# A change to a kernel

A Trainium2 kernel in Tile for eight cores. Each change is traced through the code before it is run; then its result is given, and at the end why.

## The inputs

From the reference program:

~~~python
kernel_name = 'mk_adaln_d1_jaxref_r8_ef8d47'
~~~

The reference program's inputs, by name, type and shape, before any split over the cores:

~~~text
L0_attn_x: bfloat16 [16, 256, 128]
L0_attn_inW_f: bfloat16 [512, 128]
L0_attn_convW_f: bfloat16 [256, 1, 4]
L0_attn_convB_f: bfloat16 [256]
L0_attn_xpW_f: bfloat16 [40, 256]
L0_attn_dtW_f: bfloat16 [256, 8]
L0_attn_dtB_f: bfloat16 [256]
L0_attn_Alog_f: bfloat16 [256, 16]
L0_attn_Dp_f: bfloat16 [256]
L0_attn_outW_f: bfloat16 [128, 256]
L0_attn_inW_b: bfloat16 [512, 128]
L0_attn_convW_b: bfloat16 [256, 1, 4]
L0_attn_convB_b: bfloat16 [256]
L0_attn_xpW_b: bfloat16 [40, 256]
L0_attn_dtW_b: bfloat16 [256, 8]
L0_attn_dtB_b: bfloat16 [256]
L0_attn_Alog_b: bfloat16 [256, 16]
L0_attn_Dp_b: bfloat16 [256]
L0_attn_outW_b: bfloat16 [128, 256]
L0_ffn_router_w: bfloat16 [8, 128]
L0_ffn_w1: bfloat16 [8, 128, 256]
L0_ffn_w2: bfloat16 [8, 256, 128]
L0_c: bfloat16 [16, 128]
L0_wmod: bfloat16 [128, 768]
~~~

## The kernel

This version passes the check below.

~~~python
from concourse import mybir
import concourse.bass as bass
AF = mybir.ActivationFunctionType
ALU = mybir.AluOpType
BF = mybir.dt.bfloat16
F32 = mybir.dt.float32
U32 = mybir.dt.uint32
def input_shard_spec():
    ax = ("core_a", "core_b", "hbm")
    return {"L0_attn_x": (ax, None, None), "L0_c": (ax, None)}
def kernel(tc, ins, outs):
    nc = tc.nc
    I = {k[3:]: v for k, v in ins.items()}
    out = outs[0]
    S = ("f", "b")
    W = lambda name, s: I[f"attn_{name}_{s}"]
    with tc.sbuf_pool(name="const", bufs=1) as cp, \
            tc.sbuf_pool(name="work", bufs=1) as wp, \
            tc.tile_pool(name="scratch", bufs=1, space=bass.MemoryType.DRAM) as dp, \
            tc.tile_pool(name="psum", bufs=2, space=bass.MemoryType.PSUM) as pp:
        def big(name):
            return pp.tile([128, 1024], F32, name=name, tag="big")
        def acc(name):
            return pp.tile([128, 512], F32, name=name, tag="acc")
        def misc(name):
            return pp.tile([128, 512], F32, name=name, tag="misc")
        def k1(shape, dt, name):
            return wp.tile(shape, dt, name=name, tag="k1", bufs=14)
        with tc.manual_schedule():
            body(nc, tc, I, S, W, out, cp, wp, dp, big, acc, misc, k1)
def body(nc, tc, I, S, W, out, cp, wp, dp, big, acc, misc, k1):
    crow = cp.tile([2, 128], BF, name="crow")
    rowsA = cp.tile([4, 128], BF, name="rowsA")
    rowsB = cp.tile([8, 128], BF, name="rowsB")
    x_sb = cp.tile([128, 4, 128], BF, name="x_sb")
    cw = cp.tile([128, 4, 4], BF, name="cw")
    wmod = cp.tile([128, 768], BF, name="wmod")
    al = cp.tile([128, 4, 16], BF, name="al")
    w1 = cp.tile([128, 8, 256], BF, name="w1")
    w2 = cp.tile([128, 16, 128], BF, name="w2")
    rw = cp.tile([8, 128], BF, name="rw")
    inw, xpn, dtn, own = {}, {}, {}, {}
    for s in S:
        inw[s] = k1([128, 4, 128], BF, f"inw_{s}")
        xpn[s] = cp.tile([40, 256], BF, name=f"xpn_{s}")
        dtn[s] = cp.tile([128, 2, 8], BF, name=f"dtn_{s}")
        own[s] = cp.tile([128, 256], BF, name=f"own_{s}")
    def ld_cw(eng, i):
        eng.dma_start(out=cw[:, 2 * i:2 * i + 2, :],
                      in_=W("convW", S[i])[:, :, :].rearrange("(c p) o k -> p c (o k)", p=128))
    def ld_row(eng, t, r, ap):
        eng.dma_start(out=t[r:r + 2, :], in_=ap.rearrange("(c p) -> c p", c=2))
    def ld_inw(s):
        nc.sync.dma_start(out=inw[s][:], in_=W("inW", s)[:, :].rearrange("(c p) d -> p c d", p=128))
    def ld_small(i):
        s = S[i]
        nc.sync.dma_start(out=xpn[s][:], in_=W("xpW", s)[:, :])
        nc.sync.dma_start(out=dtn[s][:], in_=W("dtW", s)[:, :].rearrange("(c p) r -> p c r", p=128))
        nc.sync.dma_start(out=al[:, 2 * i:2 * i + 2, :], in_=W("Alog", s)[:, :].rearrange("(c p) n -> p c n", p=128))
    nc.sync.dma_start(out=x_sb[:].rearrange("p (b j) d -> p b (j d)", b=2),
                      in_=I["attn_x"][:, :, :].rearrange("b (p j) d -> p b (j d)", j=2))
    nc.sync.dma_start(out=crow[:], in_=I["c"][:, :])
    ld_cw(nc.sync, 0)
    ld_inw("f")
    nc.sync.dma_start(out=wmod[:], in_=I["wmod"][:, :])
    ld_small(0)
    ld_inw("b")
    ld_cw(nc.sync, 1)
    ld_small(1)
    for r, (nm, s) in enumerate((("convB", "b"), ("dtB", "b"), ("Dp", "f"), ("Dp", "b"))):
        ld_row(nc.sync, rowsB, 2 * r, W(nm, s)[:])
    for s in S:
        nc.sync.dma_start(out=own[s][:], in_=W("outW", s)[:, :])
    nc.sync.dma_start(out=rw[:], in_=I["ffn_router_w"][:, :])
    ones = cp.tile([128, 128], F32, name="ones")
    nc.vector.memset(ones[:], 1.0)
    ident = cp.tile([128, 128], BF, name="ident")
    identf = cp.tile([128, 128], F32, name="identf")
    for t in (ident, identf):
        nc.gpsimd.affine_select(t[:], ones[:], pattern=[[1, 128]], compare_op=ALU.is_equal,
                                fill=0.0, base=0, channel_multiplier=-1)
    ld_row(nc.gpsimd, rowsA, 0, W("convB", "f")[:])
    ld_row(nc.gpsimd, rowsA, 2, W("dtB", "f")[:])
    warm = cp.tile([128, 512], BF, name="warm")
    nc.vector.memset(warm[:], 0.0)
    hpad = cp.tile([128, 2, 262], BF, name="hpad")
    nc.vector.memset(hpad[:, :, 0:3], 0.0)
    nc.vector.memset(hpad[:, :, 259:262], 0.0)
    nhalf = cp.tile([128, 4], F32, name="nhalf")
    nc.vector.memset(nhalf[:], -0.5)
    xpT, dtT = {}, {}
    for s in S:
        xpT[s] = cp.tile([128, 2, 48], BF, name=f"xpT_{s}")
        dtT[s] = cp.tile([8, 256], BF, name=f"dtT_{s}")
        nc.vector.memset(xpT[s][:, :, 24:32], 0.0)
    pw = big("ps_warm")
    psm = pw[:, 512:536]
    def warmup(n, w=512):
        for _ in range(n):
            nc.tensor.matmul(pw[:, 0:w], lhsT=warm[:, 0:128], rhs=warm[:, 0:w], start=True, stop=True)
    warmup(5)
    diagc = {0: None, 1: None}
    for i in range(2):
        diagc[i] = wp.tile([128, 2, 4, 128], BF, name=f"diagc{i}", tag="k2", bufs=2)
    def mk_diagc(i, cs):
        for c in cs:
            nc.gpsimd.affine_select(diagc[i][:, c, :, :], cw[:, 2 * i + c, :].unsqueeze(2).to_broadcast([128, 4, 128]),
                                    pattern=[[0, 4], [1, 128]], compare_op=ALU.is_equal,
                                    fill=0.0, base=0, channel_multiplier=-1)
    csil = cp.tile([128, 2], F32, name="csil")
    ps = misc("ps_c")
    nc.tensor.matmul(ps[:, 0:2], lhsT=crow[:], rhs=ident[0:2, 0:2], start=True, stop=True)
    nc.scalar.activation(csil[:], ps[:, 0:2], AF.Silu)
    cwf = cp.tile([128, 4], F32, name="cwf")
    mk_diagc(0, (0,))
    st = wp.tile([128, 4, 6], F32, name="st")
    mv = wp.tile([128, 4, 2], F32, name="mv")
    ve = wp.tile([128, 4], F32, name="ve")
    rstd = wp.tile([128, 4], F32, name="rstd")
    cs3 = cp.tile([128, 3, 2], BF, name="cs3")
    cr = wp.tile([128, 2, 2], F32, name="cr")
    xh = wp.tile([128, 4, 128], BF, name="xh")
    def stat(j):
        nc.vector.bn_stats(st[:, j, :], x_sb[:, j, :])
    def aggr(j):
        nc.vector.bn_aggr(mv[:, j, :], st[:, j, :])
    def rstd_b(b):
        sl = slice(2 * b, 2 * b + 2)
        nc.vector.tensor_scalar_add(ve[:, sl], mv[:, sl, 1], 1e-5)
        nc.gpsimd.tensor_tensor(rstd[:, sl], ve[:, sl], nhalf[:, 0:2], ALU.pow)
    def ln_x(q):
        nc.vector.tensor_scalar(xh[:, q, :], x_sb[:, q, :], mv[:, q, 0:1], rstd[:, q:q + 1], ALU.subtract, ALU.mult)
    stat(0)
    stat(1)
    aggr(0)
    nc.vector.tensor_copy(cwf[:], cw[:, 1, :])
    for k in range(4):
        nc.scalar.activation(diagc[0][:, 1, k, :], ident[:], AF.Copy, scale=cwf[:, k:k + 1])
    aggr(1)
    nc.vector.tensor_copy(cs3[:, 0, :], csil[:])
    rstd_b(0)
    nc.vector.tensor_sub(cr[:, 0, :], csil[:], cs3[:, 0, :])
    stat(2)
    nc.vector.tensor_copy(cs3[:, 1, :], cr[:, 0, :])
    stat(3)
    nc.vector.tensor_sub(cr[:, 1, :], cr[:, 0, :], cs3[:, 1, :])
    aggr(2)
    nc.vector.tensor_copy(cs3[:, 2, :], cr[:, 1, :])
    ln_x(0)
    ln_x(1)
    aggr(3)
    rstd_b(1)
    mk_diagc(1, (0, 1))
    mod = cp.tile([128, 12], F32, name="mod")
    sc1 = cp.tile([128, 4], F32, name="sc1")
    sa = lambda b: mod[:, b:b + 1]
    sb = lambda b: mod[:, 6 + b:7 + b]
    def mod_mm(js):
        for j in js:
            for k in range(3):
                nc.tensor.matmul(psm[:, 2 * j:2 * j + 2], lhsT=wmod[:, 128 * j:128 * j + 128], rhs=cs3[:, k, :],
                                 start=(k == 0), stop=(k == 2))
    cxw, zw = {}, {}
    for s in S:
        cxw[s] = cp.tile([128, 2, 4, 128], BF, name=f"cxw_{s}")
        zw[s] = cp.tile([128, 256], BF, name=f"zw_{s}")
    def prep_conv(i, c, eng):
        s = S[i]
        ps = acc("ps_cx")
        nc.tensor.matmul(ps[:], lhsT=inw[s][:, c, :], rhs=diagc[i][:, c, :, :].rearrange("p k e -> p (k e)"),
                         start=True, stop=True)
        eng(cxw[s][:, c, :, :].rearrange("p k e -> p (k e)"), ps[:])
    def prep_z(s, eng, pool):
        ps = pool("ps_zw")
        for c in range(2):
            nc.tensor.matmul(ps[:, 128 * c:128 * c + 128], lhsT=inw[s][:, 2 + c, :], rhs=ident[:],
                             start=True, stop=True)
        eng(zw[s][:], ps[:, 0:256])
    def prep_small(i, eng, pool):
        s = S[i]
        ps = pool("ps_xp")
        for c in range(2):
            nc.tensor.matmul(ps[:, 40 * c:40 * c + 40], lhsT=xpn[s][:, 128 * c:128 * c + 128],
                             rhs=ident[0:40, 0:40], start=True, stop=True)
        for c in range(2):
            nc.tensor.matmul(ps[0:8, 128 + 128 * c:256 + 128 * c], lhsT=dtn[s][:, c, :], rhs=ident[:],
                             start=True, stop=True)
        pv = ps[:, 0:80].rearrange("p (c e) -> p c e", c=2)
        eng(xpT[s][:, :, 0:24], pv[:, :, 0:24])
        eng(xpT[s][:, :, 32:48], pv[:, :, 24:40])
        eng(dtT[s][:], ps[0:8, 128:384])
    def ln_T(b, ps):
        for j in range(2):
            nc.tensor.matmul(ps[:, 128 * j:128 * j + 128], lhsT=xh[:, 2 * b + j, :], rhs=ident[:], start=True, stop=True)
    def ln_h(b, ps):
        nc.vector.tensor_scalar(hpad[:, b, 3:259].rearrange("p (t j) -> p j t", j=2),
                                ps[:, 0:256].rearrange("p (j t) -> p j t", j=2),
                                sc1[:, b:b + 1], sa(b), ALU.mult, ALU.add)
    vecA = cp.tile([128, 4], F32, name="vecA")
    vecB = cp.tile([128, 8], F32, name="vecB")
    convB = lambda i, c: vecA[:, c:c + 1] if i == 0 else vecB[:, c:c + 1]
    dtB = lambda i, c: vecA[:, 2 + c:3 + c] if i == 0 else vecB[:, 2 + c:3 + c]
    Dp = lambda i, c: vecB[:, 4 + 2 * i + c:5 + 2 * i + c]
    warmup(2)
    prep_conv(0, 0, nc.scalar.copy)
    warmup(1)
    mod_mm((0, 1))
    ps0 = misc("ps_xT")
    ln_T(0, ps0)
    nc.vector.tensor_scalar_add(sc1[:, 0:2], psm[:, 2:4], 1.0)
    nc.vector.tensor_copy(mod[:, 0:2], psm[:, 0:2])
    ln_h(0, ps0)
    prep_conv(0, 1, nc.scalar.copy)
    psr = misc("ps_rowsA")
    nc.tensor.matmul(psr[:, 0:4], lhsT=rowsA[:], rhs=ident[0:4, 0:4], start=True, stop=True)
    nc.scalar.copy(vecA[:], psr[:, 0:4])
    warmup(1, 256)
    ln_x(2)
    ln_x(3)
    u, sz, delta, duT, dtt, dB, cbc, ct, Bt = {}, {}, {}, {}, {}, {}, {}, {}, {}
    for s in S:
        for c in range(2):
            u[s, c] = cp.tile([128, 512], BF, name=f"u_{s}{c}")
            delta[s, c] = cp.tile([128, 512], F32, name=f"delta_{s}{c}")
            sz[s, c] = cp.tile([128, 512], BF, name=f"sz_{s}{c}")
        dtt[s] = cp.tile([8, 512], BF, name=f"dtt_{s}")
        ct[s] = cp.tile([48, 512], BF, name=f"ct_{s}")
        Bt[s] = cp.tile([128, 4, 16], BF, name=f"Bt_{s}")
    def bsl(bs):
        return slice(256 * bs[0], 256 * bs[-1] + 256)
    def u_mm(i, c, bs, ps):
        s = S[i]
        for n, b in enumerate(bs):
            for k in range(4):
                o = k if s == "f" else 6 - k
                nc.tensor.matmul(ps[:, 256 * n:256 * n + 256], lhsT=cxw[s][:, c, k, :], rhs=hpad[:, b, o:o + 256],
                                 start=(k == 0), stop=(k == 3))
    def u_silu(i, c, bs, ps):
        nc.scalar.activation(u[S[i], c][:, bsl(bs)], ps[:, 0:256 * len(bs)], AF.Silu, bias=convB(i, c))
    def z_mm(s, c, ps):
        nc.tensor.matmul(ps[:], lhsT=zw[s][:, 128 * c:128 * c + 128], rhs=hpad[:, :, 3:259], start=True, stop=True)
    def z_silu(s, c, ps):
        nc.scalar.activation(sz[s, c][:], ps[:], AF.Silu)
    def dc_mm(s, bs, ps):
        for c in range(2):
            nc.tensor.matmul(ps[0:48, 0:256 * len(bs)], lhsT=xpT[s][:, c, :], rhs=u[s, c][:, bsl(bs)],
                             start=(c == 0), stop=(c == 1))
    def dtt_cp(s, bs, ps, eng):
        eng(dtt[s][:, bsl(bs)], ps[0:8, 0:256 * len(bs)])
    def ct_cp(s, bs, ps):
        nc.vector.tensor_copy(ct[s][32:48, bsl(bs)], ps[32:48, 0:256 * len(bs)])
    def c_bcast(s, b, split):
        cd = dp.tile([16, 256], BF, name=f"cd_{s}{b}")
        nc.sync.dma_start(out=cd[:], in_=ct[s][32:48, 256 * b:256 * b + 256])
        cbc[s, b] = cp.tile([128, 16, 256], BF, name=f"cbc_{s}{b}", tag="cbc", bufs=3)
        n = 16 // split
        for g in range(split):
            nc.sync.dma_start(out=cbc[s, b][:, n * g:n * g + n, :],
                              in_=cd[n * g:n * g + n, :].unsqueeze(0).to_broadcast([128, n, 256]))
    def B_mm(s, bs, ps):
        for b in bs:
            for k in range(2):
                q = 2 * b + k
                for c in range(2):
                    nc.tensor.matmul(ps[:, 16 * q:16 * q + 16], lhsT=u[s, c][:, 128 * q:128 * q + 128],
                                     rhs=xpT[s][:, c, 8:24], start=(c == 0), stop=(c == 1))
    def B_cp(s, bs, ps):
        q = slice(2 * bs[0], 2 * bs[-1] + 2)
        nc.vector.tensor_copy(Bt[s][:, q, :].rearrange("p a n -> p (a n)"), ps[:, 16 * q.start:16 * q.stop])
    def B_diag(s, b, split):
        for k in range(2):
            dB[s, 2 * b + k] = cp.tile([128, 16, 128], BF, name=f"dB_{s}{2 * b + k}", tag="dB", bufs=6)
        n = 16 // split
        for g in range(split):
            for k in range(2):
                nc.gpsimd.affine_select(dB[s, 2 * b + k][:, n * g:n * g + n, :],
                                        Bt[s][:, 2 * b + k, n * g:n * g + n].unsqueeze(2).to_broadcast([128, n, 128]),
                                        pattern=[[0, n], [1, 128]], compare_op=ALU.is_equal,
                                        fill=0.0, base=0, channel_multiplier=-1)
    def dt_mm(s, c, bs, ps):
        nc.tensor.matmul(ps[:, 0:256 * len(bs)], lhsT=dtT[s][:, 128 * c:128 * c + 128], rhs=dtt[s][:, bsl(bs)],
                         start=True, stop=True)
    def sp_act(i, c, bs, ps):
        nc.scalar.activation(delta[S[i], c][:, bsl(bs)], ps[:, 0:256 * len(bs)], AF.Softplus, bias=dtB(i, c))
    def du_mul(s, b):
        r = []
        for c in range(2):
            d = wp.tile([128, 256], BF, name=f"du{c}", tag=f"du{c}", bufs=2)
            nc.vector.tensor_mul(d[:], delta[s, c][:, 256 * b:256 * b + 256], u[s, c][:, 256 * b:256 * b + 256])
            r.append(d)
        return r
    def du_T(s, b, du, eng, ps):
        duT[s, b] = cp.tile([128, 2, 256], BF, name=f"duT_{s}{b}")
        for c in range(2):
            for k in range(2):
                nc.tensor.matmul(ps[:, 256 * k + 128 * c:256 * k + 128 * c + 128],
                                 lhsT=du[c][:, 128 * k:128 * k + 128], rhs=ident[:], start=True, stop=True)
        eng(duT[s, b][:].rearrange("p a d -> p (a d)"), ps[:])
    A = cp.tile([128, 4, 16], F32, name="A")
    def mk_A(i):
        ea = wp.tile([128, 32], F32, name=f"ea{i}")
        nc.scalar.activation(ea[:], al[:, 2 * i:2 * i + 2, :].rearrange("p a n -> p (a n)"), AF.Exp)
        nc.scalar.activation(A[:, 2 * i:2 * i + 2, :].rearrange("p a n -> p (a n)"), ea[:], AF.Copy, scale=-1.0)
    vcopy = nc.vector.tensor_copy
    psu = big("ps_u")
    for c in range(2):
        u_mm(0, c, (0,), psu[:, 512 * c:512 * c + 512])
        u_silu(0, c, (0,), psu[:, 512 * c:512 * c + 512])
        if c == 0:
            ps1 = misc("ps_xT")
            ln_T(1, ps1)
            ln_h(1, ps1)
    prep_small(0, vcopy, misc)
    prep_z("f", vcopy, misc)
    for c in range(2):
        ps = acc("ps_u")
        u_mm(0, c, (1,), ps)
        u_silu(0, c, (1,), ps)
    psr = misc("ps_rowsB")
    nc.tensor.matmul(psr[:, 0:8], lhsT=rowsB[:], rhs=ident[0:8, 0:8], start=True, stop=True)
    vcopy(vecB[:], psr[:, 0:8])
    psd0 = misc("ps_dc")
    dc_mm("f", (0,), psd0)
    dtt_cp("f", (0,), psd0, vcopy)
    for c in range(2):
        ps = acc("ps_z")
        z_mm("f", c, ps)
        z_silu("f", c, ps)
    psb = misc("ps_B")
    B_mm("f", (0,), psb)
    B_cp("f", (0,), psb)
    B_diag("f", 0, 4)
    ct_cp("f", (0,), psd0)
    c_bcast("f", 0, 4)
    psc = big("ps_cxb")
    for c in range(2):
        nc.tensor.matmul(psc[:, 512 * c:512 * c + 512], lhsT=inw["b"][:, c, :],
                         rhs=diagc[1][:, c, :, :].rearrange("p k e -> p (k e)"), start=True, stop=True)
    psd1 = misc("ps_dc")
    dc_mm("f", (1,), psd1)
    dtt_cp("f", (1,), psd1, vcopy)
    spd = [acc("ps_dt"), acc("ps_dt")]
    for b in range(2):
        for c in range(2):
            nc.tensor.matmul(spd[c][:, 256 * b:256 * b + 256], lhsT=dtT["f"][:, 128 * c:128 * c + 128],
                             rhs=dtt["f"][:, 256 * b:256 * b + 256], start=True, stop=True)
            nc.scalar.activation(delta["f", c][:, 256 * b:256 * b + 256], spd[c][:, 256 * b:256 * b + 256],
                                 AF.Softplus, bias=dtB(0, c))
    mod_mm((2, 3, 4, 5))
    vcopy(mod[:, 2:12], psm[:, 2:12])
    for c in range(2):
        vcopy(cxw["b"][:, c, :, :].rearrange("p k e -> p (k e)"), psc[:, 512 * c:512 * c + 512])
    psb = misc("ps_B")
    B_mm("f", (1,), psb)
    B_cp("f", (1,), psb)
    ct_cp("f", (1,), psd1)
    c_bcast("f", 1, 1)
    nc.sync.dma_start(out=w1[:], in_=I["ffn_w1"][:, :, :].rearrange("e d f -> d e f"))
    nc.sync.dma_start(out=w2[:], in_=I["ffn_w2"][:, :, :].rearrange("e (c p) d -> p (e c) d", p=128))
    mk_A(0)
    warmup(3)
    du = du_mul("f", 0)
    du_T("f", 0, du, vcopy, misc("ps_duT"))
    du = du_mul("f", 1)
    groups = [(i, c, g) for i in range(2) for c in range(2) for g in range(4)]
    SEQ = [(0, 0), (1, 0), (0, 1), (2, 0), (1, 1), (3, 0), (2, 1), (4, 0), (3, 1), (5, 0), (6, 0), (4, 1), (7, 0)]
    SEQ += [(q, 0) for q in range(8, 16)] + [(q, 1) for q in (5, 6, 7)] + [(q, 1) for q in range(8, 16)]
    ON_DVE = {1, 10, 16, 20, 31}
    NOW = {20, 31}
    dA, pbs, hs, hcs, yps, yg = {}, {}, {}, {}, {}, {}
    dgD = cp.tile([128, 4, 128], BF, name="dgD")
    halves = []
    def exps(q, bs, ks=range(4)):
        i, c, g = groups[q]
        s = S[i]
        if (q, bs[0]) not in dA:
            if len(bs) == 2:
                t = wp.tile([128, 2, 4, 256], F32, name="dA", tag="dA", bufs=6)
            else:
                if not halves:
                    p = wp.tile([128, 2, 4, 256], F32, name="dA", tag="dA", bufs=6)
                    halves.extend([p[:, 0:1, :, :], p[:, 1:2, :, :]])
                t = halves.pop(0)
            rc = 0 if s == "f" else 255
            nc.vector.memset(t[:, :, :, rc:rc + 1], 0.0)
            for n, b in enumerate(bs):
                dA[q, b] = t[:, n, :, :]
            dA["t", q, bs[0]] = t
        t = dA["t", q, bs[0]]
        lo = 1 if s == "f" else 0
        src = delta[s, c][:].rearrange("p (b t) -> p b t", b=2)
        for k in ks:
            nc.scalar.activation(t[:, :, k, lo:lo + 255], src[:, bs[0]:bs[-1] + 1, lo:lo + 255], AF.Exp,
                                 scale=A[:, 2 * i + c, 4 * g + k:4 * g + k + 1])
    def dbu(k):
        q, b = SEQ[k]
        i, c, g = groups[q]
        s = S[i]
        pb = big("ps_dbu")
        pbs[k] = pb
        pv = pb[:].rearrange("p (n t) -> p n t", n=4)
        for h in range(2):
            for k_ in range(2):
                nc.tensor.matmul(pv[:, 2 * h:2 * h + 2, 128 * k_:128 * k_ + 128],
                                 lhsT=duT[s, b][:, k_, 128 * c:128 * c + 128],
                                 rhs=dB[s, 2 * b + k_][:, 4 * g + 2 * h:4 * g + 2 * h + 2, :], start=True, stop=True)
    def scan(k):
        q, b = SEQ[k]
        s = S[groups[q][0]]
        pb = pbs[k]
        h_ = wp.tile([128, 1024], BF, name="h_", tag="h_", bufs=3)
        hs[k] = h_
        a_ = dA[q, b].rearrange("p n t -> p (n t)")
        nsp = 4 if k in (0, 13) else 1
        for m in range(nsp):
            sl = slice(1024 // nsp * m, 1024 // nsp * (m + 1))
            if s == "f":
                nc.vector.tensor_tensor_scan(h_[:, sl], a_[:, sl], pb[:, sl], 0.0, ALU.mult, ALU.add)
            else:
                nc.vector.tensor_tensor_scan(h_[:, sl][:, ::-1], a_[:, sl][:, ::-1], pb[:, sl][:, ::-1], 0.0,
                                             ALU.mult, ALU.add)
    def hc(k):
        q, b = SEQ[k]
        i, c, g = groups[q]
        hcs[k] = wp.tile([128, 1024], BF, name="hc", tag="hc", bufs=4)
        eng = nc.vector if k in ON_DVE else nc.gpsimd
        eng.tensor_mul(hcs[k][:], hs[k][:], cbc[S[i], b][:, 4 * g:4 * g + 4, :].rearrange("p n t -> p (n t)"))
    def ysum(k):
        q, b = SEQ[k]
        i, c, g = groups[q]
        if g == 0:
            yps[b] = acc("ps_y")
            nc.tensor.matmul(yps[b][:, 0:256], lhsT=dgD[:, 2 * i + c, :], rhs=u[S[i], c][:, 256 * b:256 * b + 256],
                             start=True, stop=False)
        nc.tensor.matmul(yps[b][:, 0:256], lhsT=ident[:], rhs=warm[:, 0:256], start=False, stop=False)
        for m in range(4):
            nc.tensor.matmul(yps[b][:, 0:256], lhsT=ident[:], rhs=hcs[k][:, 256 * m:256 * m + 256],
                             start=False, stop=(g == 3 and m == 3))
    def ygate(k):
        q, b = SEQ[k]
        i, c, g = groups[q]
        if g == 3:
            yg[b, i, c] = wp.tile([128, 256], BF, name=f"yg{b}{i}{c}")
            nc.vector.tensor_mul(yg[b, i, c][:], yps[b][:, 0:256], sz[S[i], c][:, 256 * b:256 * b + 256])
    exps(0, (0,))
    exps(1, (0,))
    dbu(0)
    B_diag("f", 1, 1)
    nc.gpsimd.affine_select(dgD[:], vecB[:, 4:8].unsqueeze(2).to_broadcast([128, 4, 128]),
                            pattern=[[0, 4], [1, 128]], compare_op=ALU.is_equal,
                            fill=0.0, base=0, channel_multiplier=-1)
    exps(0, (1,))
    exps(2, (0, 1))
    gates = cp.tile([128, 4], F32, name="gates")
    hga = cp.tile([128, 2], F32, name="hga")
    dga = cp.tile([128, 2, 128], BF, name="dga")
    owT = cp.tile([128, 2, 2, 2, 128], BF, name="owT")
    gbb = cp.tile([128, 2, 128], F32, name="gbb")
    rT = cp.tile([128, 8], F32, name="rT")
    iota8 = cp.tile([128, 8], F32, name="iota8")
    def bg_gates():
        P = nc.gpsimd
        P.tensor_scalar(sc1[:, 2:4], mod[:, 8:10], 1.0, None, ALU.add)
        gt = wp.tile([128, 3, 4], F32, name="gt")
        for i, col in enumerate((4, 10)):
            g = mod[:, col:col + 2]
            sl = slice(2 * i, 2 * i + 2)
            P.tensor_scalar(gt[:, 0, sl], g, 0.0, 2.0, ALU.is_ge, ALU.mult)
            P.tensor_scalar(gt[:, 0, sl], gt[:, 0, sl], -1.0, None, ALU.add)
            P.tensor_tensor(gt[:, 1, sl], g, gt[:, 0, sl], ALU.mult)
            P.tensor_scalar(gt[:, 1, sl], gt[:, 1, sl], 0.25, None, ALU.max)
            P.tensor_tensor(gates[:, sl], gt[:, 1, sl], gt[:, 0, sl], ALU.mult)
        P.tensor_scalar(hga[:], gates[:, 0:2], 0.5, None, ALU.mult)
        P.affine_select(dga[:], hga[:].unsqueeze(2).to_broadcast([128, 2, 128]),
                        pattern=[[0, 2], [1, 128]], compare_op=ALU.is_equal,
                        fill=0.0, base=0, channel_multiplier=-1)
        P.iota(iota8[:], pattern=[[1, 8]], base=0, channel_multiplier=0, allow_small_or_imprecise_dtypes=True)
    def bg_ow(i):
        ps = misc("ps_ow")
        for c in range(2):
            nc.tensor.matmul(ps[:, 256 * c:256 * c + 256], lhsT=own[S[i]][:, 128 * c:128 * c + 128],
                             rhs=dga[:].rearrange("p b o -> p (b o)"), start=True, stop=True)
        nc.scalar.copy(owT[:, :, i, :, :].rearrange("p b c o -> p c b o"),
                       ps[:].rearrange("p (c b o) -> p c b o", c=2, b=2))
    def bg_gb():
        dg = wp.tile([128, 2, 128], F32, name="dg")
        for b in range(2):
            nc.scalar.activation(dg[:, b, :], identf[:], AF.Copy, scale=gates[:, 2 + b:3 + b])
        ps = misc("ps_gb")
        nc.tensor.matmul(ps[:, 0:256], lhsT=ones[:], rhs=dg[:].rearrange("p b o -> p (b o)"), start=True, stop=True)
        nc.tensor.matmul(ps[:, 256:264], lhsT=rw[:], rhs=ident[0:8, 0:8], start=True, stop=True)
        nc.scalar.copy(gbb[:].rearrange("p b o -> p (b o)"), ps[:, 0:256])
        nc.scalar.copy(rT[:], ps[:, 256:264])
    T = {0: {}, 1: {}}
    units = [(i, c) for i in range(2) for c in range(2)]
    def t_o(b, units, ps):
        for j in range(2):
            for i, c in units:
                nc.tensor.matmul(ps[j][:, 0:128], lhsT=yg[b, i, c][:].rearrange("p (t j) -> p j t", j=2)[:, j, :],
                                 rhs=owT[:, b, i, c, :], start=((i, c) == (0, 0)), stop=((i, c) == (1, 1)))
    def t_x1(b, ps):
        t = T[b]
        x1 = t["x1"] = k1([128, 2, 128], F32, f"x1_{b}")
        st2 = wp.tile([128, 2, 6], F32, name=f"st2_{b}")
        mv2 = wp.tile([128, 2, 2], F32, name=f"mv2_{b}")
        ve2 = wp.tile([128, 2], F32, name=f"ve2_{b}")
        rs2 = wp.tile([128, 2], F32, name=f"rs2_{b}")
        for j in range(2):
            nc.vector.tensor_add(x1[:, j, :], ps[j][:, 0:128], x_sb[:, 2 * b + j, :])
        for j in range(2):
            nc.vector.bn_stats(st2[:, j, :], x1[:, j, :])
        for j in range(2):
            nc.vector.bn_aggr(mv2[:, j, :], st2[:, j, :])
        nc.vector.tensor_scalar_add(ve2[:], mv2[:, :, 1], 1e-5)
        nc.gpsimd.tensor_tensor(rs2[:], ve2[:], nhalf[:, 0:2], ALU.pow)
        t["mv2"], t["rs2"] = mv2, rs2
        if b == 0:
            t_xh2(b)
    def t_xh2(b):
        t = T[b]
        xh2 = t["xh2"] = k1([128, 2, 128], F32, f"xh2_{b}")
        for j in range(2):
            (nc.gpsimd if b == 0 else nc.vector).tensor_scalar(
                xh2[:, j, :], t["x1"][:, j, :], t["mv2"][:, j, 0:1], t["rs2"][:, j:j + 1], ALU.subtract, ALU.mult)
    def t_h2(b):
        t = T[b]
        ps = [misc("ps_hT"), misc("ps_hT")]
        for j in range(2):
            nc.tensor.transpose(ps[j][:, 0:128], t["xh2"][:, j, :], identf[:])
        h2f = t["h2f"] = k1([128, 256], F32, f"h2f_{b}")
        h2 = t["h2"] = wp.tile([128, 256], BF, name=f"h2_{b}")
        def h2a(o, j):
            nc.scalar.activation(o[:, 128 * j:128 * j + 128], ps[j][:, 0:128], AF.Identity,
                                 scale=sc1[:, 2 + b:3 + b], bias=sb(b))
        def h2v(o, j):
            nc.vector.tensor_scalar(o[:, 128 * j:128 * j + 128], ps[j][:, 0:128], sc1[:, 2 + b:3 + b], sb(b),
                                    ALU.mult, ALU.add)
        if b == 0:
            for o in (h2, h2f):
                for j in range(2):
                    h2a(o, j)
        else:
            h2v(h2, 0)
            h2a(h2, 1)
            h2a(h2f, 0)
            h2v(h2f, 1)
        t["gl"] = {}
        t["oe"] = wp.tile([128, 4, 2, 2, 128], BF, name=f"oe_{b}", tag="oe", bufs=1)
    def t_router(b):
        t = T[b]
        ps = misc("ps_r")
        for j in range(2):
            nc.tensor.matmul(ps[:, 8 * j:8 * j + 8], lhsT=t["h2f"][:, 128 * j:128 * j + 128], rhs=rT[:],
                             start=True, stop=True)
        lg = t["lg"] = wp.tile([128, 2, 8], F32, name=f"lg_{b}")
        (nc.scalar.copy if b == 0 else vcopy)(lg[:].rearrange("p j e -> p (j e)"), ps[:, 0:16])
    def t_e1(b, e):
        t = T[b]
        ps = (misc, acc)[e % 2 if b == 1 else 0]("ps_e1")
        for c in range(2):
            nc.tensor.matmul(ps[:, 256 * c:256 * c + 256], lhsT=w1[:, e, 128 * c:128 * c + 128], rhs=t["h2"][:],
                             start=True, stop=True)
        gl = t["gl"][e] = k1([128, 2, 256], BF, "gl")
        nc.scalar.activation(gl[:].rearrange("p c t -> p (c t)"), ps[:], AF.Gelu)
    def t_top(b):
        t = T[b]
        lg = t["lg"]
        mx = wp.tile([128, 2, 8], F32, name=f"mx_{b}")
        ix = wp.tile([128, 2, 8], U32, name=f"ix_{b}")
        ixf = t["ixf"] = wp.tile([128, 2, 2], F32, name=f"ixf_{b}")
        dd = wp.tile([128, 2], F32, name=f"dd_{b}")
        th = t["th"] = wp.tile([128, 2], F32, name=f"th_{b}")
        for j in range(2):
            nc.vector.max(mx[:, j, :], lg[:, j, :])
        nc.vector.tensor_sub(dd[:], mx[:, :, 0], mx[:, :, 1])
        nc.scalar.activation(th[:], dd[:], AF.Tanh, scale=0.5)
        for j in range(2):
            nc.vector.max_index(ix[:, j, :], mx[:, j, :], lg[:, j, :])
        nc.vector.tensor_copy(ixf[:], ix[:, :, 0:2])
    def t_we(b):
        t = T[b]
        ww = wp.tile([128, 2, 2], F32, name=f"ww_{b}")
        nc.vector.tensor_scalar(ww[:, 0, :], t["th"][:], 0.5, 0.5, ALU.mult, ALU.add)
        nc.vector.tensor_scalar(ww[:, 1, :], t["th"][:], -0.5, 0.5, ALU.mult, ALU.add)
        wf = wp.tile([128, 2, 2, 8], F32, name=f"wf_{b}")
        for j in range(2):
            for k in range(2):
                nc.vector.tensor_scalar(wf[:, k, j, :], iota8[:], t["ixf"][:, j, k:k + 1], ww[:, k, j:j + 1],
                                        ALU.is_equal, ALU.mult)
        we = t["we"] = wp.tile([128, 2, 8], F32, name=f"we_{b}")
        nc.vector.tensor_add(we[:], wf[:, 0, :, :], wf[:, 1, :, :])
    def t_e2(b, p):
        t = T[b]
        ps = misc("ps_e2") if b == 0 else big("ps_e2")
        for j in range(2):
            for e in (2 * p, 2 * p + 1):
                o = 256 * j + 128 * (e % 2)
                for c in range(2):
                    nc.tensor.matmul(ps[:, o:o + 128], lhsT=t["gl"][e][:, c, 128 * j:128 * j + 128],
                                     rhs=w2[:, 2 * e + c, :], start=(c == 0), stop=(c == 1))
        if b == 0:
            for j in range(2):
                for e in range(2):
                    nc.scalar.activation(t["oe"][:, p, j, e, :], ps[:, 256 * j + 128 * e:256 * j + 128 * e + 128],
                                         AF.Copy, scale=t["we"][:, j, 2 * p + e:2 * p + e + 1])
        else:
            nc.vector.tensor_mul(t["oe"][:, p, :, :, :],
                                 ps[:, 0:512].rearrange("p (j e d) -> p j e d", j=2, e=2),
                                 t["we"][:, :, 2 * p:2 * p + 2].unsqueeze(3).to_broadcast([128, 2, 2, 128]))
    def t_sum(b, p):
        t = T[b]
        if p == 0:
            t["ps_f"] = (misc if b == 0 else acc)("ps_f")
        for e in range(2):
            nc.tensor.matmul(t["ps_f"][:, 0:256], lhsT=ident[:], rhs=t["oe"][:, p, :, e, :],
                             start=(p == 0 and e == 0), stop=(p == 3 and e == 1))
    def tail_warm():
        pz = big("ps_warm")
        for _ in range(6):
            nc.tensor.matmul(pz[:, 0:512], lhsT=warm[:, 0:128], rhs=warm[:], start=True, stop=True)
    def t_out(b):
        t = T[b]
        ft = k1([128, 2, 128], F32, f"ft_{b}")
        nc.vector.tensor_mul(ft[:], t["ps_f"][:, 0:256].rearrange("p (j d) -> p j d", j=2),
                             gbb[:, b, :].unsqueeze(1).to_broadcast([128, 2, 128]))
        mine = wp.tile([128, 256], BF, name=f"mine_{b}")
        nc.vector.tensor_add(mine[:], ft[:].rearrange("p j d -> p (j d)"), t["x1"][:].rearrange("p j d -> p (j d)"))
        every = wp.tile([128, 8, 256], BF, name=f"every{b}")
        with tc.collective(replica_groups=[list(range(8))], shared_outs=[every[:]], sems=1) as cc:
            (recv,) = cc.sems
            cc.remote_dma_broadcast_einops(every[:], mine[:], remote_sem=recv, repeat="R p f -> S p R f")
            cc.wait_inc(recv, 16, acquire=[every[:]])
        nc.sync.dma_start(out=out[:, :, :].rearrange("(r b) (p j) d -> b p r (j d)", b=2, j=2)[b], in_=every[:])
    keep = {}
    tailE = [(q, (0,)) for q in range(9, 16)] + [(q, (1,)) for q in (5, 6, 7)] + [(q, (1,)) for q in range(8, 16)]
    def nextE():
        exps(*tailE.pop(0))
    def slot_pe(k):
        if k == 0:
            exps(1, (1,))
            du_T("f", 1, du, vcopy, misc("ps_duT"))
            bg_gates()
        elif k == 1:
            exps(3, (0, 1))
        elif k == 2:
            exps(4, (0, 1))
            prep_z("b", nc.scalar.copy, misc)
            prep_small(1, nc.scalar.copy, misc)
        elif k == 3:
            mk_A(1)
        elif k == 4:
            exps(5, (0,))
            keep["u0"] = misc("ps_u")
            u_mm(1, 0, (0, 1), keep["u0"])
        elif k == 5:
            keep["u1"] = misc("ps_u")
            u_mm(1, 1, (0, 1), keep["u1"])
        elif k == 6:
            for c in range(2):
                u_silu(1, c, (0, 1), keep[f"u{c}"])
            for c in range(2):
                ps = misc("ps_z")
                z_mm("b", c, ps)
                z_silu("b", c, ps)
            exps(6, (0,))
        elif k == 8:
            keep["dc"] = misc("ps_dc")
            dc_mm("b", (0, 1), keep["dc"])
            dtt_cp("b", (0, 1), keep["dc"], nc.scalar.copy)
            keep["B"] = misc("ps_B")
            B_mm("b", (0, 1), keep["B"])
        elif k == 9:
            B_cp("b", (0, 1), keep["B"])
            ct_cp("b", (0, 1), keep["dc"])
            c_bcast("b", 0, 1)
            exps(7, (0,))
            B_diag("b", 0, 1)
        elif k == 10:
            for c in range(2):
                ps = misc("ps_dt")
                dt_mm("b", c, (0, 1), ps)
                sp_act(1, c, (0, 1), ps)
        elif k == 11:
            keep["du"] = du_mul("b", 0)
            exps(8, (0,), range(0, 2))
        elif k == 12:
            nextE(), nextE(), nextE(), nextE()
        elif k == 14:
            keep["du"] = du_mul("b", 1)
        elif k == 15:
            du_T("b", 1, keep["du"], nc.scalar.copy, misc("ps_duT"))
            B_diag("b", 1, 1)
            c_bcast("b", 1, 1)
        elif k == 16:
            bg_ow(0)
        elif k == 17:
            bg_ow(1)
        elif k == 18:
            bg_gb()
        elif k == 22:
            pso = [misc("ps_o"), misc("ps_o")]
            t_o(0, units, pso)
            t_x1(0, pso)
        elif k == 24:
            t_h2(0)
        elif k == 25:
            t_router(0)
        elif k == 26:
            t_top(0)
            t_e1(0, 0)
            t_e1(0, 1)
        elif k == 27:
            t_we(0)
            t_e1(0, 2)
            t_e1(0, 3)
        elif k == 28:
            t_e1(0, 4)
            t_e1(0, 5)
        elif k == 29:
            t_e1(0, 6)
            t_e1(0, 7)
        elif k == 30:
            t_e2(0, 0)
            t_e2(0, 1)
        elif k == 31:
            t_e2(0, 2)
            t_e2(0, 3)
        if 13 <= k and tailE and k != 26:
            nextE()
        if 17 <= k <= 20:
            nextE()
    last = len(SEQ) - 1
    for k in range(len(SEQ)):
        if k < last and k != 12:
            dbu(k + 1)
        if k >= 2 and k - 2 not in NOW:
            ysum(k - 2)
        if k - 1 in NOW:
            ysum(k - 1)
        if k == 12:
            du_T("b", 0, keep["du"], nc.scalar.copy, misc("ps_duT"))
            exps(8, (0,), range(2, 4))
            dbu(13)
        scan(k)
        if k in NOW or k not in ON_DVE:
            hc(k)
        if k >= 1 and k - 1 in ON_DVE and k - 1 not in NOW:
            hc(k - 1)
        for m in (k - 2, k - 1):
            if m >= 0 and ((m in NOW) == (m == k - 1)):
                ygate(m)
        slot_pe(k)
    pso = [misc("ps_o"), misc("ps_o")]
    t_o(1, units[:3], pso)
    ysum(last - 1)
    ysum(last)
    ygate(last)
    t_o(1, units[3:], pso)
    t_x1(1, pso)
    for p in range(4):
        t_sum(0, p)
    t_out(0)
    tail_warm()
    t_xh2(1)
    t_h2(1)
    t_e1(1, 0)
    t_router(1)
    t_e1(1, 1)
    t_top(1)
    for e in range(2, 8):
        t_e1(1, e)
    t_we(1)
    t_e2(1, 0)
    t_e2(1, 1)
    t_sum(1, 0)
    t_e2(1, 2)
    t_sum(1, 1)
    t_e2(1, 3)
    t_sum(1, 2)
    t_sum(1, 3)
    t_out(1)
~~~

## The check

Each version is built for the chip and then run in the instruction-level simulator with its race detector on. The run must end, and the outputs must be finite and agree with the reference within bounds. A version can fail by a data race, a semaphore race, a deadlock, NaN or inf, wrong values, a read of memory that it has not written, or a refusal by the build. The simulator fills memory that was never written with NaN and refuses most reads of bytes that still belong to an earlier tile. Tile gives a tile its slot at its first write; tiles of one tag take their slots in the order in which the code first writes them, while other ready work may be reordered; a deadlock over slots is found when the kernel is built.

## Change 1, to the kernel above

~~~diff
--- before.py
+++ after.py
@@ -302,10 +302,10 @@
         nc.scalar.activation(ea[:], al[:, 2 * i:2 * i + 2, :].rearrange("p a n -> p (a n)"), AF.Exp)
         nc.scalar.activation(A[:, 2 * i:2 * i + 2, :].rearrange("p a n -> p (a n)"), ea[:], AF.Copy, scale=-1.0)
     vcopy = nc.vector.tensor_copy
-    psu = big("ps_u")
     for c in range(2):
-        u_mm(0, c, (0,), psu[:, 512 * c:512 * c + 512])
-        u_silu(0, c, (0,), psu[:, 512 * c:512 * c + 512])
+        ps = acc("ps_u")
+        u_mm(0, c, (0,), ps)
+        u_silu(0, c, (0,), ps)
         if c == 0:
             ps1 = misc("ps_xT")
             ln_T(1, ps1)
@@ -316,56 +316,53 @@
         ps = acc("ps_u")
         u_mm(0, c, (1,), ps)
         u_silu(0, c, (1,), ps)
-    psr = misc("ps_rowsB")
-    nc.tensor.matmul(psr[:, 0:8], lhsT=rowsB[:], rhs=ident[0:8, 0:8], start=True, stop=True)
-    vcopy(vecB[:], psr[:, 0:8])
     psd0 = misc("ps_dc")
     dc_mm("f", (0,), psd0)
     dtt_cp("f", (0,), psd0, vcopy)
+    psb = misc("ps_B")
+    B_mm("f", (0,), psb)
+    B_cp("f", (0,), psb)
+    B_diag("f", 0, 4)
     for c in range(2):
         ps = acc("ps_z")
         z_mm("f", c, ps)
         z_silu("f", c, ps)
-    psb = misc("ps_B")
-    B_mm("f", (0,), psb)
-    B_cp("f", (0,), psb)
-    B_diag("f", 0, 4)
     ct_cp("f", (0,), psd0)
     c_bcast("f", 0, 4)
+    psd1 = misc("ps_dc")
+    dc_mm("f", (1,), psd1)
+    dtt_cp("f", (1,), psd1, vcopy)
+    psb = misc("ps_B")
+    B_mm("f", (1,), psb)
     psc = big("ps_cxb")
     for c in range(2):
         nc.tensor.matmul(psc[:, 512 * c:512 * c + 512], lhsT=inw["b"][:, c, :],
                          rhs=diagc[1][:, c, :, :].rearrange("p k e -> p (k e)"), start=True, stop=True)
-    psd1 = misc("ps_dc")
-    dc_mm("f", (1,), psd1)
-    dtt_cp("f", (1,), psd1, vcopy)
-    spd = [acc("ps_dt"), acc("ps_dt")]
-    for b in range(2):
-        for c in range(2):
-            nc.tensor.matmul(spd[c][:, 256 * b:256 * b + 256], lhsT=dtT["f"][:, 128 * c:128 * c + 128],
-                             rhs=dtt["f"][:, 256 * b:256 * b + 256], start=True, stop=True)
-            nc.scalar.activation(delta["f", c][:, 256 * b:256 * b + 256], spd[c][:, 256 * b:256 * b + 256],
-                                 AF.Softplus, bias=dtB(0, c))
+    for c in range(2):
+        vcopy(cxw["b"][:, c, :, :].rearrange("p k e -> p (k e)"), psc[:, 512 * c:512 * c + 512])
+    B_cp("f", (1,), psb)
+    ct_cp("f", (1,), psd1)
+    for c in range(2):
+        ps = acc("ps_dt")
+        dt_mm("f", c, (0, 1), ps)
+        sp_act(0, c, (0, 1), ps)
+    psr = misc("ps_rowsB")
+    nc.tensor.matmul(psr[:, 0:8], lhsT=rowsB[:], rhs=ident[0:8, 0:8], start=True, stop=True)
+    vcopy(vecB[:], psr[:, 0:8])
     mod_mm((2, 3, 4, 5))
     vcopy(mod[:, 2:12], psm[:, 2:12])
-    for c in range(2):
-        vcopy(cxw["b"][:, c, :, :].rearrange("p k e -> p (k e)"), psc[:, 512 * c:512 * c + 512])
-    psb = misc("ps_B")
-    B_mm("f", (1,), psb)
-    B_cp("f", (1,), psb)
-    ct_cp("f", (1,), psd1)
     c_bcast("f", 1, 1)
     nc.sync.dma_start(out=w1[:], in_=I["ffn_w1"][:, :, :].rearrange("e d f -> d e f"))
     nc.sync.dma_start(out=w2[:], in_=I["ffn_w2"][:, :, :].rearrange("e (c p) d -> p (e c) d", p=128))
     mk_A(0)
-    warmup(3)
+    warmup(4)
     du = du_mul("f", 0)
     du_T("f", 0, du, vcopy, misc("ps_duT"))
     du = du_mul("f", 1)
     groups = [(i, c, g) for i in range(2) for c in range(2) for g in range(4)]
     SEQ = [(0, 0), (1, 0), (0, 1), (2, 0), (1, 1), (3, 0), (2, 1), (4, 0), (3, 1), (5, 0), (6, 0), (4, 1), (7, 0)]
     SEQ += [(q, 0) for q in range(8, 16)] + [(q, 1) for q in (5, 6, 7)] + [(q, 1) for q in range(8, 16)]
-    ON_DVE = {1, 10, 16, 20, 31}
+    ON_DVE = {1, 10, 20, 31}
     NOW = {20, 31}
     dA, pbs, hs, hcs, yps, yg = {}, {}, {}, {}, {}, {}
     dgD = cp.tile([128, 4, 128], BF, name="dgD")
@@ -424,7 +421,9 @@
         i, c, g = groups[q]
         hcs[k] = wp.tile([128, 1024], BF, name="hc", tag="hc", bufs=4)
         eng = nc.vector if k in ON_DVE else nc.gpsimd
-        eng.tensor_mul(hcs[k][:], hs[k][:], cbc[S[i], b][:, 4 * g:4 * g + 4, :].rearrange("p n t -> p (n t)"))
+        cv = cbc[S[i], b][:, 4 * g:4 * g + 4, :].rearrange("p n t -> p (n t)")
+        for sl in ((slice(0, 512), slice(512, 1024)) if k == 31 else (slice(0, 1024),)):
+            eng.tensor_mul(hcs[k][:, sl], hs[k][:, sl], cv[:, sl])
     def ysum(k):
         q, b = SEQ[k]
         i, c, g = groups[q]
@@ -453,6 +452,7 @@
     exps(2, (0, 1))
     gates = cp.tile([128, 4], F32, name="gates")
     hga = cp.tile([128, 2], F32, name="hga")
+    hgb = cp.tile([128, 2], F32, name="hgb")
     dga = cp.tile([128, 2, 128], BF, name="dga")
     owT = cp.tile([128, 2, 2, 2, 128], BF, name="owT")
     gbb = cp.tile([128, 2, 128], F32, name="gbb")
@@ -471,6 +471,7 @@
             P.tensor_scalar(gt[:, 1, sl], gt[:, 1, sl], 0.25, None, ALU.max)
             P.tensor_tensor(gates[:, sl], gt[:, 1, sl], gt[:, 0, sl], ALU.mult)
         P.tensor_scalar(hga[:], gates[:, 0:2], 0.5, None, ALU.mult)
+        P.tensor_scalar(hgb[:], gates[:, 2:4], 0.5, None, ALU.mult)
         P.affine_select(dga[:], hga[:].unsqueeze(2).to_broadcast([128, 2, 128]),
                         pattern=[[0, 2], [1, 128]], compare_op=ALU.is_equal,
                         fill=0.0, base=0, channel_multiplier=-1)
@@ -485,7 +486,7 @@
     def bg_gb():
         dg = wp.tile([128, 2, 128], F32, name="dg")
         for b in range(2):
-            nc.scalar.activation(dg[:, b, :], identf[:], AF.Copy, scale=gates[:, 2 + b:3 + b])
+            nc.scalar.activation(dg[:, b, :], identf[:], AF.Copy, scale=hgb[:, b:b + 1])
         ps = misc("ps_gb")
         nc.tensor.matmul(ps[:, 0:256], lhsT=ones[:], rhs=dg[:].rearrange("p b o -> p (b o)"), start=True, stop=True)
         nc.tensor.matmul(ps[:, 256:264], lhsT=rw[:], rhs=ident[0:8, 0:8], start=True, stop=True)
@@ -541,9 +542,9 @@
                     h2a(o, j)
         else:
             h2v(h2, 0)
-            h2a(h2, 1)
+            h2a(h2f, 1)
+            h2v(h2, 1)
             h2a(h2f, 0)
-            h2v(h2f, 1)
         t["gl"] = {}
         t["oe"] = wp.tile([128, 4, 2, 2, 128], BF, name=f"oe_{b}", tag="oe", bufs=1)
     def t_router(b):
@@ -577,18 +578,18 @@
         for j in range(2):
             nc.vector.max_index(ix[:, j, :], mx[:, j, :], lg[:, j, :])
         nc.vector.tensor_copy(ixf[:], ix[:, :, 0:2])
+        oh = wp.tile([128, 2, 2, 8], F32, name=f"oh_{b}")
+        nc.vector.tensor_tensor(oh[:], iota8[:].unsqueeze(1).unsqueeze(1).to_broadcast([128, 2, 2, 8]),
+                                ixf[:].unsqueeze(3).to_broadcast([128, 2, 2, 8]), ALU.is_equal)
+        sd = t["sd"] = wp.tile([128, 2, 2, 8], F32, name=f"sd_{b}")
+        nc.vector.tensor_add(sd[:, 0, :, :], oh[:, :, 0, :], oh[:, :, 1, :])
+        nc.vector.tensor_sub(sd[:, 1, :, :], oh[:, :, 0, :], oh[:, :, 1, :])
     def t_we(b):
         t = T[b]
-        ww = wp.tile([128, 2, 2], F32, name=f"ww_{b}")
-        nc.vector.tensor_scalar(ww[:, 0, :], t["th"][:], 0.5, 0.5, ALU.mult, ALU.add)
-        nc.vector.tensor_scalar(ww[:, 1, :], t["th"][:], -0.5, 0.5, ALU.mult, ALU.add)
-        wf = wp.tile([128, 2, 2, 8], F32, name=f"wf_{b}")
-        for j in range(2):
-            for k in range(2):
-                nc.vector.tensor_scalar(wf[:, k, j, :], iota8[:], t["ixf"][:, j, k:k + 1], ww[:, k, j:j + 1],
-                                        ALU.is_equal, ALU.mult)
         we = t["we"] = wp.tile([128, 2, 8], F32, name=f"we_{b}")
-        nc.vector.tensor_add(we[:], wf[:, 0, :, :], wf[:, 1, :, :])
+        for j in range(2):
+            nc.vector.scalar_tensor_tensor(we[:, j, :], t["sd"][:, 1, j, :], t["th"][:, j:j + 1], t["sd"][:, 0, j, :],
+                                           ALU.mult, ALU.add)
     def t_e2(b, p):
         t = T[b]
         ps = misc("ps_e2") if b == 0 else big("ps_e2")
@@ -610,7 +611,7 @@
     def t_sum(b, p):
         t = T[b]
         if p == 0:
-            t["ps_f"] = (misc if b == 0 else acc)("ps_f")
+            t["ps_f"] = acc("ps_f")
         for e in range(2):
             nc.tensor.matmul(t["ps_f"][:, 0:256], lhsT=ident[:], rhs=t["oe"][:, p, :, e, :],
                              start=(p == 0 and e == 0), stop=(p == 3 and e == 1))
@@ -618,13 +619,15 @@
         pz = big("ps_warm")
         for _ in range(6):
             nc.tensor.matmul(pz[:, 0:512], lhsT=warm[:, 0:128], rhs=warm[:], start=True, stop=True)
-    def t_out(b):
+    def t_mine(b):
         t = T[b]
         ft = k1([128, 2, 128], F32, f"ft_{b}")
         nc.vector.tensor_mul(ft[:], t["ps_f"][:, 0:256].rearrange("p (j d) -> p j d", j=2),
                              gbb[:, b, :].unsqueeze(1).to_broadcast([128, 2, 128]))
-        mine = wp.tile([128, 256], BF, name=f"mine_{b}")
+        mine = t["mine"] = wp.tile([128, 256], BF, name=f"mine_{b}")
         nc.vector.tensor_add(mine[:], ft[:].rearrange("p j d -> p (j d)"), t["x1"][:].rearrange("p j d -> p (j d)"))
+    def t_out(b):
+        mine = T[b]["mine"]
         every = wp.tile([128, 8, 256], BF, name=f"every{b}")
         with tc.collective(replica_groups=[list(range(8))], shared_outs=[every[:]], sems=1) as cc:
             (recv,) = cc.sems
@@ -689,8 +692,9 @@
             keep["du"] = du_mul("b", 1)
         elif k == 15:
             du_T("b", 1, keep["du"], nc.scalar.copy, misc("ps_duT"))
+            c_bcast("b", 1, 1)
+        elif k == 20:
             B_diag("b", 1, 1)
-            c_bcast("b", 1, 1)
         elif k == 16:
             bg_ow(0)
         elif k == 17:
@@ -750,7 +754,8 @@
             if m >= 0 and ((m in NOW) == (m == k - 1)):
                 ygate(m)
         slot_pe(k)
-    pso = [misc("ps_o"), misc("ps_o")]
+    pso = big("ps_o")
+    pso = [pso[:, 0:512], pso[:, 512:1024]]
     t_o(1, units[:3], pso)
     ysum(last - 1)
     ysum(last)
@@ -759,18 +764,22 @@
     t_x1(1, pso)
     for p in range(4):
         t_sum(0, p)
-    t_out(0)
     tail_warm()
     t_xh2(1)
     t_h2(1)
+    t_mine(0)
     t_e1(1, 0)
     t_router(1)
     t_e1(1, 1)
     t_top(1)
-    for e in range(2, 8):
-        t_e1(1, e)
+    t_e1(1, 2)
+    t_e1(1, 3)
     t_we(1)
+    t_e1(1, 4)
+    t_e1(1, 5)
     t_e2(1, 0)
+    t_e1(1, 6)
+    t_e1(1, 7)
     t_e2(1, 1)
     t_sum(1, 0)
     t_e2(1, 2)
@@ -778,4 +787,6 @@
     t_e2(1, 3)
     t_sum(1, 2)
     t_sum(1, 3)
+    t_out(0)
+    t_mine(1)
     t_out(1)
~~~

### Trace

1. The hunks, in order.
- First b=0 `u_mm`/`u_silu`: one `big` tile becomes two `acc` tiles.
- Forward setup: rowsB/`vecB` moves later; `B_mm`/`B_diag` precede z; dc, B and psc are reordered; dt becomes N=512 per c; `warmup(4)`.
- `ON_DVE` loses 16. `hc(31)` is split in two.
- New `hgb` [128,2] replaces `gates[:,2:4]` in `bg_gb`.
- `t_h2(1)` redistributes its four ops over DVE and ACT.
- `t_top`/`t_we`: new `oh`, `sd`, and `scalar_tensor_tensor`.
- `ps_f` of b=0 moves from `misc` to `acc`. `t_out` splits into `t_mine` and `t_out`.
- `B_diag("b",1,1)` moves from slot 15 to slot 20.
- The last `pso` becomes one `big` tile. The tail is reordered, with both collectives at the end.

2. PSUM totals: `big` 2 tiles × 2 banks, `acc` 2, `misc` 2, so 8 banks, unchanged. `big` order is now ps_warm, ps_cxb, then dbu(0). ps_warm lives until `warmup(4)`, but ps_cxb takes the free second slot. dbu(0) follows `warmup(4)` on PE, and psc's readers, the two `vcopy` into `cxw["b"]`, need nothing later. No cycle.

3. `acc` order: ps_cx, ps_cx, u, u, u, u, z, z, dt, dt, then ps_y. Every one is drained by a ScalarE op written right after its matmuls. The third waits for the `nc.scalar.copy` of the first ps_cx, already ahead on that queue. Reads cover only columns written: `ps[:, 0:256]` for one b, 512 for dt.

4. `misc` order here: xT, xp, zw, psd0, psB0, psd1, psB1, rowsB, duT, two slots. psd0 lives until `ct_cp("f",(0,))`. Does a PE first write wait for a DVE op that itself waits behind it? DVE order: dtt_cp 0, B_cp 0, ct_cp 0, dtt_cp 1, cxw copies, B_cp 1, ct_cp 1. PE order: dc 0, B 0, z, dc 1, B 1, psc, dt, rowsB. psd1 needs B_cp 0, and psB1 needs ct_cp 0; both depend only on dc 0 and B 0. rowsB needs B_cp 1, behind the cxw copies of psc, which PE has already issued. It closes.

5. Is `vecB` read before its later write? `sp_act(0,…)` uses `dtB(0,c)`, which is `vecA[:, 2+c]`. `u_silu(0,…)` uses vecA. The first vecB reader is the `dgD` select, after the move. `mod[:,2:12]` is still written before `bg_gates`. The warmup writes bank 0 of ps_warm and psm lies in bank 1, so the DVE read of psm shares no bank with it.

6. k=16 is (11,0). `hc(16)` now runs on Pool in trip 16 through `k not in ON_DVE`; trip 17 no longer emits it. `ysum(16)` is in trip 18. `h_` has three slots, so scan(19) waits for a Pool op issued three trips earlier. Operands are SBUF only, legal for Pool. `hc(31)` writes 0:512 and 512:1024, which together cover all four `ysum` slices.

7. `B_diag("b",1,1)` at slot 20: SEQ places (8,1) at k=13+8+3=24, and `dbu(24)` is emitted in trip 23, before its scan in trip 24. dbu(21..23) are forward groups reading dB f2, f3. The six dB slots hold f0, f1 and b0 pairs; f0's last reader is dbu(12), (7,0), so the fourth pair finds space. The `elif` chain tests distinct k, and 20 had no other branch. `c_bcast` stays at 15; it reuses cbc f0, last read by hc(12).

8. Router arithmetic. Formerly w0=0.5+0.5·th and w1=0.5−0.5·th. Now `oh[p,j,k,e]` compares iota with `ixf[p,j,k]`; `sd[:,0]`=oh0+oh1, `sd[:,1]`=oh0−oh1. The result is (oh0−oh1)·th+(oh0+oh1), so the chosen entries hold 1±th, exactly twice the old weights. `hgb` is 0.5·`gates[:,2:4]`, and `gbb` is built from it, so the product is restored, powers of two costing no precision. `th` is written before `t_we` in both b, and both `we` consumers get the doubled scale.

9. Operand legality. `oh` uses three free dims; `t_e2(1)` already uses an uncollapsible [2,2,128] broadcast of `we` in `tensor_mul`, and iota's zero steps fit the same form. All inputs are fp32 in SBUF starting at partition 0, so the quadrant hazard the Trainium skill gives for two SBUF inputs does not arise. The scalar `th[:, j:j+1]` is [128,1] fp32. `hgb` is written by Pool in slot 0, after `gates`, and read by ACT in slot 18 with fp32 scale per partition. New scratch is a few hundred bytes, partly offset by `ww` and `wf` leaving.

10. `t_h2(1)`: DVE does h2 0 and h2 1; ACT does h2f 1 and h2f 0. All four pieces are written. The two PSUM tiles are in separate banks, and DVE and ACT swap banks between ops; Tile orders any same-bank pair within a tensor, so no bank collision is left.

11. The tail's `big` tiles. pso takes the slot freed by scan(30), issued in the loop. Its halves are separate banks, so the two open `t_o` groups do not clear each other's bits; the intervening `ysum` matmuls write `acc`. pz then takes the slot of scan(31). `t_e2(1,p)` tiles follow, freed by `t_x1(1)`, the finished warmup, and each `tensor_mul`.

12. The tail's `acc` tiles: ps_f(0), e1, e3, e5, e7, ps_f(1). ps_y of both b is drained by `ygate` before. `t_mine(0)` drains ps_f(0) after `t_h2(1)` on DVE, written before any `t_e1(1)`. The e tiles drain through Gelu on ACT, whose gl writes need k1 slots.

13. k1, 14 slots: inw_f, inw_b, x1_0, xh2_0, h2f_0, eight gl, x1_1, then xh2_1, h2f_1, ft_0. Taken strictly in rotation, ft_0 (seventeenth) would fall on x1_0's slot, and x1_0 is read by `tensor_add(mine…)` after ft_0's first write: a deadlock. Is the slot fixed by rotation? In the passing code `big` runs ps_warm, ps_u, ps_cxb; rotation would put ps_cxb on ps_warm, still needed by the later `mod_mm((2,3,4,5))` behind it on PE, and that build would lock. So slots come from whatever is released. At ft_0, xh2_0, h2f_0 and the eight old gl have had their last readers. ft_0 gets one of these.

14. The later gl of b=1 need eight slots: x1_1, xh2_1, h2f_1 and ft_0, with x1_0 until `mine`, leave at least nine. `oe` has one slot; oe_1's first write is in `t_e2(1,0)` after all `t_sum(0,·)`. `t_e2(1,0)` reads gl 0, 1, already written, and `we` from `t_we(1)` just above.

15. Collectives: `mine_0` is stored under `T[0]["mine"]` before `t_out(0)`, and `mine_1` before `t_out(1)`. Each has its own `every`, its own context and semaphore request, and waits 16 before its output DMA. The order 0 then 1 is the same on all cores, and nothing between depends on the first's output. How the collective hands out semaphores is not printed; the per-collective lines are the same.

16. Weighing: the riskiest new access is ft_0's first write while x1_0 is live. It is closed by the slot reuse that `big` already requires, with ten dead k1 tiles available. The doubled weights are closed by `hgb`, and the moved `B_diag` by dbu(24) in trip 23. No fault remains; the forecast is a pass.

Verdict before the run: it passes the check (chance of passing: 87 in 100).

### Result

The version passed the check.

## Why change 1 passed

A near version deadlocked:

~~~text
concourse.bass_interp.DeadlockException: Deadlock detected!
Tile ps_hT_1404 (needed by I-1406, InstMatmult from kernel.py::530) is waiting for a slot of tag 'misc' of pool 'psum' (bufs=2); all of that tag's slots are held by ps_f_1384, ps_hT_1403.
If the tiles on a line above must be live at the same time, raise bufs= for their tag or give some of them another tag.
Core 0, ins I-1410, InstActivation from kernel.py::534 deadlocked waiting for instruction I-1406, InstMatmult from kernel.py::530 to complete in instruction I-1410
[cut]
~~~

From that version to this one:

~~~diff
--- before.py
+++ after.py
@@ -612,5 +612,5 @@
         t = T[b]
         if p == 0:
-            t["ps_f"] = (misc if b == 0 else acc)("ps_f")
+            t["ps_f"] = acc("ps_f")
         for e in range(2):
             nc.tensor.matmul(t["ps_f"][:, 0:256], lhsT=ident[:], rhs=t["oe"][:, p, :, e, :],
~~~

The place most likely to break is `t_h2(1)`, which needs both slots of tag `misc` for its two `ps_hT` tiles. The change moves the read of `ps_f` (the `ft` multiply) out of the old `t_out(0)`, written before `t_h2(1)`, into `t_mine(0)`, written after it. A `ps_f` in `misc` would therefore still hold one of the two slots.

`t["ps_f"] = acc("ps_f")` prevents that. The near version differs only there: `misc if b == 0`. Its message names `ps_f_1384` and `ps_hT_1403` as the holders and `ps_hT_1404` as waiting.

The cycle, read from the code: the second transpose needs a slot. `ps_f` is freed by the DVE multiply in `t_mine(0)`, behind `h2v(h2, 1)`, which reads the second transpose. `ps_hT_1403` is freed only after `h2a(h2f, 0)`, behind `h2a(h2f, 1)` on ACT, which also reads the second transpose; I-1410 waiting for I-1406 is likely that activation.

In `acc`, `ps_f` holds one of two slots and `t_e1(1, 1)` takes the other; `t_mine(0)`, written before both `t_e1` calls named here, drains `ps_f` before `t_e1(1, 3)` needs a slot given back. In the kernel before the change, `misc` was safe because `t_out(0)` drained `ps_f` ahead of `t_h2(1)`.

The rule, from the message and the check's description: a tile waits for a slot of its tag until a holder is released.

On a chip. No chip run of this version is shown, and a pass in the simulator leaves that open.

The trace in hindsight. One sentence is false, without bearing on the result: step 3's "Every one is drained by a ScalarE op" does not hold for the `ps_y` in its list, which `ygate` drains with `nc.vector.tensor_mul`, as step 12 says. Step 12 comes nearest the deciding point: "`t_mine(0)` drains ps_f(0) after `t_h2(1)` on DVE", with `ps_f` counted in `acc`. It never sets that beside the two `misc` slots which step 10's transposes need, so the reason for the tag move stays unstated, and step 16 names `ft_0` in `k1` as the riskiest access instead. Step 13's inference about slot reuse and its count (`ft_0` seventeenth over 14 slots) hold on recount.

Step 15 rested on lines not printed, how the collective hands out semaphores; the pass settles that doubt for the simulator only, and the `k1` one at the build, where a deadlock over slots is found.

To carry over. When a reader of a PSUM tile is moved later on its engine's in-order stream, count the slots of that tile's tag that the instructions now ahead of the reader need, since they may wait for the slot it would free.
